# A change to a kernel

A Trainium2 kernel in Tile for eight cores. Each change is traced through the code before it is run; then its result is given, and at the end why.

## The inputs

From the reference program:

~~~python
kernel_name = 'mk_prb_d1_jaxref_r4_cb0548'
~~~

The reference program's inputs, by name, type and shape, before any split over the cores:

~~~text
L0_attn_hidden_states: bfloat16 [2, 4096, 256]
L0_attn_W_in: bfloat16 [256, 1288]
L0_attn_conv_w: bfloat16 [768, 4]
L0_attn_conv_b: bfloat16 [768]
L0_attn_dt_bias: bfloat16 [8]
L0_attn_A_log: bfloat16 [8]
L0_attn_D: bfloat16 [8]
L0_attn_rms_w: bfloat16 [512]
L0_attn_W_out: bfloat16 [512, 256]
L0_attn_ln_g: bfloat16 [256]
L0_attn_ln_b: bfloat16 [256]
L0_ffn_weight: bfloat16 [256, 256]
L0_ffn_aux_weight1: bfloat16 [256, 256]
L0_ffn_aux_weight2: bfloat16 [256, 256]
L0_ffn_bias: bfloat16 [256]
~~~

## The kernel

This version passes the check below.

~~~python
import numpy as np
import concourse.bass as bass
from concourse import mybir
from concourse.replica_groups import get_cc_xor_peer_info
F32 = mybir.dt.float32
BF16 = mybir.dt.bfloat16
ACT = mybir.ActivationFunctionType
ALU = mybir.AluOpType
ET = mybir.EngineType
PSUM = bass.MemoryType.PSUM
P = 128
NC = 8
T = P * NC
DM = 256
NH = 8
EPS = 1e-5
def input_shard_spec():
    return {"L0_attn_hidden_states": ("core_a", ("core_b", "hbm"), None)}
def bc(ap, axis, n):
    return ap.unsqueeze(axis).to_broadcast(
        list(ap.shape[:axis]) + [n] + list(ap.shape[axis:])
    )
def heads(ap):
    return ap.rearrange("p (t q two) -> p t q two", t=4, two=2)
def per_head(ap):
    return ap.rearrange("p (t two) -> p t two", two=2).unsqueeze(2).to_broadcast([ap.shape[0], 4, 64, 2])
def kernel(tc, ins, outs):
    nc = tc.nc
    out = outs[0]
    pfx = "L0_attn_"
    hs = ins[pfx + "hidden_states"][:, :, :].rearrange("b t d -> (b t) d")
    w_in = ins[pfx + "W_in"]
    ecs_dram = nc.dram_tensor("ecs_dram", [64, P], BF16)
    import contextlib
    with contextlib.ExitStack() as st:
        cp = st.enter_context(tc.sbuf_pool(name="cp", bufs=1))
        wk = st.enter_context(tc.sbuf_pool(name="wk", bufs=2))
        ps_big = st.enter_context(tc.psum_pool(name="ps_big", bufs=3))
        ps_st = st.enter_context(tc.psum_pool(name="ps_st", bufs=2))
        ps_sm = st.enter_context(tc.psum_pool(name="ps_sm", bufs=2))
        ps_ms = st.enter_context(tc.psum_pool(name="ps_ms", bufs=1))
        srecv = cp.tile([P, 3, 528], BF16, name="srecv")
        stail = cp.tile([P, 3, 16], BF16, name="stail")
        recv = cp.tile([P, 7, NC, DM], BF16, name="recv")
        halo = cp.tile([P, DM], BF16, name="halo")
        hrest = cp.tile([P, DM], BF16, name="hrest")
        nc.vector.memset(halo[:], 0.0)
        nc.vector.memset(srecv[:], 0.0)
        nc.vector.memset(srecv[:, :, 512:528].bitcast(F32), 1.0)
        cc = st.enter_context(
            tc.collective(
                replica_groups=[list(range(8))],
                shared_outs=[srecv[:], stail[:], recv[:], halo[:], hrest[:]],
                sems=2 + NC,
            )
        )
        nc.scalar.preload_act_table_set("natural_log_exp_and_others")
        x_sb = cp.tile([P, NC, DM], BF16, name="x_sb")
        xv = hs.rearrange("(c p) d -> p c d", p=P)
        nc.sync.dma_start(out=x_sb[:, 0:4, :], in_=xv[:, 0:4, :])
        nc.sync.dma_start(out=x_sb[:, 4:8, :], in_=xv[:, 4:8, :])
        convw = cp.tile([P, 6, 2, 4], BF16, name="convw")
        cwv = ins[pfx + "conv_w"][:, :].rearrange("(t b c) k -> c t b k", b=2, c=64)
        w_sb = cp.tile([P, 2, 1288], BF16, name="w_sb")
        wv = w_in[:, :].rearrange("(k p) n -> p k n", p=P)
        for sh in range(2):
            nc.scalar.dma_start(out=convw[64 * sh:64 * sh + 64], in_=cwv)
        nc.scalar.dma_start(out=w_sb[:, :, 512:1288], in_=wv[:, :, 512:1288])
        b_bc = cp.tile([P, DM], BF16, name="b_bc")
        nc.sync.dma_start(out=b_bc[:], in_=ins[pfx + "ln_b"][:].unsqueeze(0).to_broadcast([P, DM]))
        ffw = cp.tile([P, 3, 2, DM], BF16, name="ffw")
        for i, nm in enumerate(["L0_ffn_weight", "L0_ffn_aux_weight1", "L0_ffn_aux_weight2"]):
            nc.sync.dma_start(out=ffw[:, i], in_=ins[nm][:, :].rearrange("(k p) n -> p k n", p=P))
        alog = cp.tile([P, NH], BF16, name="alog")
        nc.sync.dma_start(out=alog[:], in_=ins[pfx + "A_log"][:].unsqueeze(0).to_broadcast([P, NH]))
        dtb = cp.tile([P, NH], BF16, name="dtb")
        nc.sync.dma_start(out=dtb[:], in_=ins[pfx + "dt_bias"][:].unsqueeze(0).to_broadcast([P, NH]))
        convb = cp.tile([P, 2], BF16, name="convb")
        nc.sync.dma_start(out=convb[:], in_=ins[pfx + "conv_b"][512:768].rearrange("(t p) -> p t", p=P))
        cbx = cp.tile([P, 512], BF16, name="cbx")
        nc.vector.memset(cbx[:], 0.0)
        for r in (0, 32):
            nc.sync.dma_start(out=cbx[r:r + 1, :], in_=ins[pfx + "conv_b"][0:512].unsqueeze(0))
        dsb = cp.tile([P, NH], BF16, name="dsb")
        nc.sync.dma_start(out=dsb[:], in_=ins[pfx + "D"][:].unsqueeze(0).to_broadcast([P, NH]))
        nc.sync.dma_start(out=w_sb[:, :, 0:512], in_=wv[:, :, 0:512])
        wo_sb = cp.tile([P, 4, DM], BF16, name="wo_sb")
        nc.sync.dma_start(out=wo_sb[:], in_=ins[pfx + "W_out"][:, :].rearrange("(k p) n -> p k n", p=P))
        rmsw = cp.tile([P, 4], BF16, name="rmsw")
        nc.sync.dma_start(out=rmsw[:], in_=ins[pfx + "rms_w"][:].rearrange("(t p) -> p t", p=P))
        g_bc = cp.tile([P, DM], BF16, name="g_bc")
        nc.sync.dma_start(out=g_bc[:], in_=ins[pfx + "ln_g"][:].unsqueeze(0).to_broadcast([P, DM]))
        fbias = cp.tile([P, DM], BF16, name="fbias")
        nc.vector.memset(fbias[:], 0.0)
        for r in (0, 32):
            nc.sync.dma_start(out=fbias[r:r + 1, :], in_=ins["L0_ffn_bias"][:].unsqueeze(0))
        ones = cp.tile([P, P], BF16, name="ones")
        nc.vector.memset(ones[:], 1.0)
        ident = cp.tile([P, P], BF16, name="ident")
        nc.gpsimd.affine_select(out=ident[:], in_=ones[:], pattern=[[-1, P]], compare_op=ALU.is_equal,
                                fill=0.0, base=0, channel_multiplier=1)
        triu = cp.tile([P, P], BF16, name="triu")
        nc.gpsimd.affine_select(out=triu[:], in_=ones[:], pattern=[[1, P]], compare_op=ALU.is_ge,
                                fill=0.0, base=0, channel_multiplier=-1)
        slow = cp.tile([P, P], BF16, name="slow")
        nc.gpsimd.affine_select(out=slow[:], in_=ones[:], pattern=[[-1, P]], compare_op=ALU.is_gt,
                                fill=0.0, base=0, channel_multiplier=1)
        e0 = cp.tile([P, P], BF16, name="e0")
        for r in (0, 32):
            nc.gpsimd.affine_select(out=e0[r:r + 32, :], in_=ones[r:r + 32, :], pattern=[[0, P]],
                                    compare_op=ALU.is_equal, fill=0.0, base=0, channel_multiplier=1)
        inv512 = cp.tile([P, 1], BF16, name="inv512")
        nc.vector.memset(inv512[:], 1.0 / 512.0)
        epsc = cp.tile([P, 1], F32, name="epsc")
        nc.vector.memset(epsc[:], EPS)
        dident = cp.tile([P, NH, P], BF16, name="dident")
        warm = ps_ms.tile([P, 512], F32, name="warm", tag="ms")
        wrhs = cp.tile([P, 512], BF16, name="wrhs")
        nc.vector.memset(wrhs[:], 0.0)
        for i in range(10):
            nc.tensor.matmul(warm[:], lhsT=ones[:], rhs=wrhs[:], start=True, stop=True)
        st.enter_context(tc.manual_schedule(engines={ET.Activation, ET.DVE, ET.PE, ET.Pool}))
        for arm in tc.SwitchCoreId([ET.Pool], n=128):
            q = arm.logical % 4
            q2 = (q + 1) % 4
            peer = get_cc_xor_peer_info(arm.logical, q ^ q2, node_id_4=arm.node_id_4)
            cc.remote_dma(halo[:] if q2 else hrest[:], x_sb[:, NC - 1, :], remote_sem=cc.sems[1 + NC], pid=peer.peer_pid,
                          routing_id=peer.peer_routing_id, dma_engine_mask=peer.peer_dma_mask)
            x = q ^ ((q - 1) % 4)
            inc = bin(get_cc_xor_peer_info(arm.logical ^ x, x, node_id_4=arm.node_id_4).peer_dma_mask).count("1")
            cc.wait_inc(cc.sems[1 + NC], inc, acquire=[halo[:]])
        st6 = cp.tile([P, NC + 1, 6], F32, name="st6")
        mv = cp.tile([P, NC + 1, 2], F32, name="mv")
        rstd = cp.tile([P, NC + 1], F32, name="rstd")
        nbias = cp.tile([P, NC + 1], F32, name="nbias")
        xn = cp.tile([P, NC + 1, DM], BF16, name="xn")
        xnT = cp.tile([P, 2, T], BF16, name="xnT")
        xnTh = cp.tile([P, 2, 4], BF16, name="xnTh")
        slot = [0, 1, 2, 3, 5, 6, 7, 8, 4]
        def rows(c):
            return slice(0, P)
        def x_of(c):
            return halo[:] if c == NC else x_sb[:, c, :]
        def ln_norm(eng, c):
            i, r = slot[c], rows(c)
            if eng is nc.scalar:
                eng.activation(xn[:, c, :], x_sb[:, c, :], ACT.Identity, bias=nbias[:, i:i + 1], scale=rstd[:, i:i + 1])
            else:
                eng.tensor_scalar(out=xn[r, c, :], in0=x_of(c), scalar1=mv[r, i, 0:1],
                                  scalar2=rstd[r, i:i + 1], op0=ALU.subtract, op1=ALU.mult)
        def ln_bn(c):
            nc.vector.bn_stats(out=st6[rows(c), slot[c], :], in_=x_of(c))
        def ln_aggr(c):
            nc.vector.bn_aggr(out=mv[rows(c), slot[c], :], in_=st6[rows(c), slot[c], :])
        def ln_rstd(lo, hi):
            nc.scalar.activation(rstd[:, lo:hi], mv[:, lo:hi, 1], ACT.Ln, bias=epsc[:])
            nc.scalar.activation(rstd[:, lo:hi], rstd[:, lo:hi], ACT.Exp, scale=-0.5)
        def ln_nbias(lo):
            i = slot[lo]
            nc.vector.scalar_tensor_tensor(out=nbias[:, i + 3:i + 4], in0=mv[:, i + 3:i + 4, 0], scalar=-1.0,
                                           in1=rstd[:, i + 3:i + 4], op0=ALU.mult, op1=ALU.mult)
        def xn_tr(hf, k):
            pt = ps_sm.tile([P, 512], BF16, name="pt", tag="sm")
            for j in range(4):
                nc.tensor.transpose(pt[:, j * P:(j + 1) * P], xn[:, hf * 4 + j, k * P:(k + 1) * P], ident[:])
            return pt
        def xn_transpose(hf, between=None):
            for k in range(2):
                if k and between:
                    between()
                pt = ps_sm.tile([P, 512], BF16, name="pt", tag="sm")
                for j in range(4):
                    nc.tensor.transpose(pt[:, j * P:(j + 1) * P], xn[:, hf * 4 + j, k * P:(k + 1) * P], ident[:])
                if k == 0:
                    nc.scalar.copy(xnT[:, k, hf * 512:(hf + 1) * 512], pt[:])
                else:
                    nc.vector.tensor_copy(xnT[:, k, hf * 512:(hf + 1) * 512], pt[:])
        def keep_warm(n, dst=warm):
            for _ in range(n):
                nc.tensor.matmul(dst[:], lhsT=ones[:], rhs=wrhs[:], start=True, stop=True)
        nc.vector.memset(mv[:, 4, :], 1.0)
        aexp = cp.tile([P, NH], F32, name="aexp")
        def ln_pair(c):
            ln_bn(c)
            ln_bn(c + 1)
            ln_aggr(c)
            ln_aggr(c + 1)
            ln_rstd(slot[c], slot[c] + 2)
        ln_pair(0)
        ln_pair(2)
        ln_norm(nc.vector, 0)
        ln_norm(nc.vector, 1)
        ln_nbias(0)
        ln_norm(nc.scalar, 3)
        ln_norm(nc.vector, 2)
        def stats45():
            ln_bn(4)
            ln_bn(5)
            ln_aggr(4)
            ln_aggr(5)
        fT = cp.tile([P, 2, DM], BF16, name="fT")
        uT = cp.tile([P, 2, DM], BF16, name="uT")
        fw = cp.tile([P, 2, DM], BF16, name="fw")
        def ffn_w0():
            ptw = ps_st.tile([P, 2, DM], BF16, name="ptw", tag="st")
            for i in range(2):
                for j in range(2):
                    nc.tensor.transpose(ptw[:, j, i * P:(i + 1) * P], ffw[:, 0, i, j * P:(j + 1) * P], ident[:])
            return ptw
        def ffn_w1():
            pu = ps_big.tile([P, 2, DM], F32, name="pu", tag="big")
            for e in range(2):
                for k in range(2):
                    nc.tensor.matmul(pu[:, e, :], lhsT=ffw[:, 1, k, e * P:(e + 1) * P], rhs=fT[:, k, :],
                                     start=(k == 0), stop=(k == 1))
            return pu
        def ffn_w2():
            pu2 = ps_big.tile([P, 2, DM], F32, name="pu2", tag="big")
            for i in range(2):
                for k in range(2):
                    nc.tensor.matmul(pu2[:, i, :], lhsT=uT[:, k, i * P:(i + 1) * P], rhs=ffw[:, 2, k, :],
                                     start=(k == 0), stop=(k == 1))
            return pu2
        xn_transpose(0, stats45)
        ln_rstd(slot[4], slot[4] + 2)
        ptw = ffn_w0()
        nc.scalar.copy(fT[:], ptw[:])
        cdiag = cp.tile([P, 6, 2, 2, 64], BF16, name="cdiag")
        order = [4, 0, 1, 2, 3]
        for ts in (slice(4, 6), slice(0, 2), slice(2, 4)):
            for sh in range(2):
                pr = slice(64 * sh, 64 * sh + 64)
                nc.gpsimd.affine_select(
                    out=cdiag[pr, ts].rearrange("p t b k c -> p (t b k) c"),
                    in_=convw[pr, ts].rearrange("p t b (k two) -> p (t b k) two", two=2)[:, :, sh:sh + 1].to_broadcast([64, 8, 64]),
                    pattern=[[0, 8], [-1, 64]], compare_op=ALU.is_equal, fill=0.0, base=0, channel_multiplier=1)
        pre = cp.tile([P, 6, T + 4], BF16, name="pre")
        act = cp.tile([P, 2, T], BF16, name="act")
        convbf = cp.tile([P, 2], F32, name="convbf")
        def pre_mm(hf, t, pool=None):
            pp = (pool or ps_big).tile([P, 512], F32, name="pp", tag="st" if pool else "big")
            for k in range(2):
                nc.tensor.matmul(pp[:], lhsT=w_sb[:, k, 512 + t * P:512 + (t + 1) * P],
                                 rhs=xnT[:, k, hf * 512:(hf + 1) * 512], start=(k == 0), stop=(k == 1))
            return pp
        def pre_evac(hf, t, eng, pp):
            dst = pre[:, t, 4 + hf * 512:4 + (hf + 1) * 512]
            if eng is nc.scalar:
                eng.copy(dst, pp[:])
            else:
                eng.tensor_copy(dst, pp[:])
        def pre_proj(hf, t, eng, pool=None):
            pre_evac(hf, t, eng, pre_mm(hf, t, pool))
        stk = cp.tile([P, 6, 2, T + 4], BF16, name="stk")
        def stack(ts, j0, j1, eng=nc.sync):
            for b in range(2):
                for sh in range(2):
                    eng.dma_start(out=stk[64 * sh:64 * sh + 64, ts, b, j0:j1],
                                  in_=pre[64 * b:64 * b + 64, ts, j0 + sh:j1 + sh])
        def conv(hf, t):
            pc = ps_big.tile([P, 512], F32, name="pc", tag="big")
            for p in range(2):
                for b in range(2):
                    nc.tensor.matmul(pc[64 * b:64 * b + 64, :], lhsT=cdiag[:, t, b, p, :],
                                     rhs=stk[:, t, b, 1 + 2 * p + hf * 512:1 + 2 * p + hf * 512 + 512],
                                     start=(p == 0), stop=(p == 1), skip_group_check=True)
            nc.scalar.activation(act[:, t - 4, hf * 512:(hf + 1) * 512], pc[:], ACT.Silu, bias=convbf[:, t - 4:t - 3])
        ecsb = cp.tile([P, NC, NH, P], BF16, name="ecsb")
        xtok = cp.tile([P, NC, 512], BF16, name="xtok")
        xdt = cp.tile([P, NC, 512], BF16, name="xdt")
        btok = cp.tile([P, NC, P], BF16, name="btok")
        sl = cp.tile([P, NC - 1, 512], BF16, name="sl")
        def b_tok(hf):
            pb = ps_sm.tile([P, 512], BF16, name="pb", tag="sm")
            for j in range(4):
                nc.tensor.transpose(pb[:, j * P:(j + 1) * P], act[:, 0, (hf * 4 + j) * P:(hf * 4 + j + 1) * P], ident[:])
            nc.scalar.copy(btok[:, hf * 4:hf * 4 + 4, :].rearrange("p c n -> p (c n)"), pb[:])
        pxs = {}
        def conv_bias(c):
            for i in range(2):
                px = pxs[c + i] = ps_big.tile([P, 512], F32, name="px", tag="big")
                r = slice(32 * i, 32 * i + 32)
                nc.tensor.matmul(px[:], lhsT=e0[r, :], rhs=cbx[r, :], start=True, stop=False, skip_group_check=True)
        def conv_x(c):
            if c % 2 == 0:
                conv_bias(c)
            px = pxs.pop(c)
            for t in range(4):
                for b in range(2):
                    for p in range(2):
                        nc.tensor.matmul(px[:, t * P + 64 * b:t * P + 64 * b + 64],
                                         lhsT=stk[:, t, b, 1 + 2 * p + c * P:1 + 2 * p + (c + 1) * P],
                                         rhs=cdiag[:, t, b, p, :], start=False, stop=(p == 1), skip_group_check=True)
            nc.scalar.activation(xtok[:, c, :].rearrange("p (t q two) -> p t two q", t=4, two=2),
                                 px[:].rearrange("p (t two q) -> p t two q", t=4, two=2), ACT.Silu)
        xfs = {}
        def x_scale(c):
            xf = xfs[c] = wk.tile([P, 512], BF16, name="xf", bufs=4)
            nc.vector.tensor_tensor(out=heads(xf[:]), in0=heads(xtok[:, c, :]), in1=per_head(fdec[:, c, :]), op=ALU.mult)
            nc.gpsimd.tensor_tensor(out=heads(xdt[:, c, :]), in0=heads(xtok[:, c, :]), in1=per_head(dt[:, c, :]),
                                    op=ALU.mult)
        sds = {}
        def state_decay(c):
            sds[c] = wk.tile([P, 512], BF16, name="sd")
            nc.vector.tensor_tensor(out=heads(sds[c][:]), in0=heads(sl[:, c - 1, :]), in1=per_head(dec[:, c, :]),
                                    op=ALU.mult)
        def state_mm(c):
            pst = psts[c] = ps_st.tile([P, 512], F32, name="pst", tag="st")
            nc.tensor.matmul(pst[:], lhsT=btok[:, c, :], rhs=xfs.pop(c)[:], start=True, stop=True)
        def state_add(c):
            pst = psts.pop(c)
            if c == 0:
                nc.scalar.copy(sl[:, 0, :], pst[:])
                return
            sn = sl[:, c, :] if c < NC - 1 else ssend[:, 0:512]
            nc.vector.tensor_tensor(out=sn, in0=sds.pop(c)[:], in1=pst[:], op=ALU.add)
        psts = {}
        def state_chunk(c):
            state_mm(c)
            state_add(c)
        zs = cp.tile([P, 4, T], BF16, name="zs")
        def z_proj(hf, t, pool=None):
            pz = (pool or ps_sm).tile([P, 512], F32, name="pz", tag="big" if pool else "sm")
            for k in range(2):
                nc.tensor.matmul(pz[:], lhsT=w_sb[:, k, t * P:(t + 1) * P], rhs=xnT[:, k, hf * 512:(hf + 1) * 512],
                                 start=(k == 0), stop=(k == 1))
            nc.scalar.activation(zs[:, t, hf * 512:(hf + 1) * 512], pz[:], ACT.Silu)
        ths = {}
        tsum = cp.tile([P, NC, DM], BF16, name="tsum")
        pfs = {}
        def ffn_bias(c):
            for i in range(2):
                pf = pfs[c + 2 * i] = ps_sm.tile([P, 2, DM], F32, name="pf", tag="sm")
                r = slice(32 * i, 32 * i + 32)
                nc.tensor.matmul(pf[:], lhsT=e0[r, :], rhs=bc(fbias[r, :], 1, 2), start=True, stop=False,
                                 skip_group_check=True)
        def ffn(c):
            if c % 4 == 0:
                ffn_bias(c)
            pf = pfs.pop(c)
            for j in range(2):
                for k in range(2):
                    nc.tensor.matmul(pf[:, j, :], lhsT=xnT[:, k, (c + j) * P:(c + j + 1) * P], rhs=fw[:, k, :],
                                     start=False, stop=(k == 1), skip_group_check=True)
            th = wk.tile([P, 2, DM], BF16, name="th", bufs=4)
            nc.scalar.activation(th[:], pf[:], ACT.Tanh)
            ths[c] = th
        def t_add(c, eng):
            eng.tensor_tensor(out=tsum[:, c:c + 2], in0=tsum[:, c:c + 2], in1=ths.pop(c)[:], op=ALU.add)
        gm = cp.tile([P, NC, P], BF16, name="gm")
        cdec = ecsb
        pgs = {}
        def g_half(hf):
            pg = pgs[hf] = ps_ms.tile([P, 4, P], F32, name="pg", tag="ms")
            for j in range(4):
                c = hf * 4 + j
                nc.tensor.matmul(pg[:, j, :], lhsT=act[:, 0, c * P:(c + 1) * P], rhs=act[:, 1, c * P:(c + 1) * P],
                                 start=True, stop=True)
        def gm_half(hf):
            nc.vector.tensor_tensor(out=gm[:, hf * 4:hf * 4 + 4, :], in0=pgs.pop(hf)[:], in1=bc(triu[:], 1, 4), op=ALU.mult)
        def c_decay(c, eng=nc.vector):
            eng.tensor_tensor(out=cdec[:, c], in0=ecsb[:, c], in1=bc(act[:, 1, c * P:(c + 1) * P], 1, NH),
                                    op=ALU.mult)
        rmsf = cp.tile([P, 4], F32, name="rmsf")
        woc = cp.tile([P, 4, DM], BF16, name="woc")
        wst = cp.tile([P, 4, 6], F32, name="wst")
        wmv = cp.tile([P, 4, 2], F32, name="wmv")
        def wstats():
            nc.vector.tensor_copy(rmsf[:], rmsw[:])
            nc.vector.tensor_copy(convbf[:], convb[:])
            for t in range(4):
                nc.vector.bn_stats(out=wst[:, t, :], in_=wo_sb[:, t, :])
            for t in range(4):
                nc.vector.bn_aggr(out=wmv[:, t, :], in_=wst[:, t, :])
        def wapply():
            for t in range(4):
                nc.vector.tensor_scalar(out=woc[:, t, :], in0=wo_sb[:, t, :], scalar1=wmv[:, t, 0:1],
                                        scalar2=rmsf[:, t:t + 1], op0=ALU.subtract, op1=ALU.mult)
        A, V = nc.scalar, nc.vector
        pre_proj(0, 0, A)
        ln_pair(6)
        ln_bn(NC)
        ln_aggr(NC)
        ln_rstd(4, 5)
        ln_norm(nc.vector, 4)
        ln_norm(nc.vector, 5)
        ln_nbias(4)
        ln_norm(nc.scalar, 7)
        ln_norm(nc.vector, 6)
        ln_norm(nc.vector, NC)
        pre_proj(0, 1, A)
        p02 = pre_mm(0, 2)
        p03 = pre_mm(0, 3, ps_st)
        p04 = pre_mm(0, 4, ps_st)
        pts = [xn_tr(1, k) for k in range(2)]
        pth = ps_ms.tile([P, 2, P], BF16, name="pth", tag="ms")
        for k in range(2):
            nc.tensor.transpose(pth[:, k, :], xn[:, NC, k * P:(k + 1) * P], ident[:])
        pre_evac(0, 2, V, p02)
        nc.scalar.copy(xnT[:, 0, 512:1024], pts[0][:])
        def tadd(c, eng):
            return eng.tensor_tensor(out=tsum[:, c], in0=x_sb[:, c, :], in1=b_bc[:], op=ALU.add)
        tc.keep_in_program_order(tadd(6, nc.vector))
        nc.vector.tensor_copy(xnTh[:, :, 0:3], pth[:, :, P - 3:P])
        php = ps_ms.tile([P, 6, 4], F32, name="php", tag="ms")
        for t in range(6):
            for k in range(2):
                nc.tensor.matmul(php[:, t, 0:3], lhsT=w_sb[:, k, 512 + t * P:512 + (t + 1) * P], rhs=xnTh[:, k, 0:3],
                                 start=(k == 0), stop=(k == 1))
        nc.scalar.copy(xnT[:, 1, 512:1024], pts[1][:])
        pre_evac(0, 3, V, p03)
        nc.vector.tensor_copy(pre[:, :, 1:4], php[:, :, 0:3])
        stack(slice(0, 4), 1, 515)
        for c in range(NC - 2):
            tadd(c, nc.gpsimd)
        nc.scalar.activation(aexp[:], alog[:], ACT.Exp)
        dtp = ps_sm.tile([P, NC, NH], F32, name="dtp", tag="sm")
        for c in range(NC):
            for k in range(2):
                nc.tensor.matmul(dtp[:, c, :], lhsT=xnT[:, k, c * P:(c + 1) * P], rhs=w_sb[:, k, 1280:1288],
                                 start=(k == 0), stop=(k == 1))
        dtr = cp.tile([P, NC, NH], F32, name="dtr")
        nc.vector.tensor_tensor(out=dtr[:], in0=dtp[:], in1=bc(dtb[:], 1, NC), op=ALU.add)
        dta = cp.tile([P, NC * NH], F32, name="dta")
        dtf = dtr[:].rearrange("p c h -> p (c h)")
        nc.vector.scalar_tensor_tensor(out=dta[:], in0=dtf, scalar=-1.0, in1=dtf, op0=ALU.mult, op1=ALU.min)
        tc.keep_in_program_order(tadd(7, nc.vector))
        pre_evac(0, 4, A, p04)
        nc.scalar.activation(dta[:], dta[:], ACT.Exp)
        nc.scalar.activation(dta[:], dta[:], ACT.Ln, bias=1.0)
        p14 = pre_mm(1, 4)
        p10 = pre_mm(1, 0)
        p11 = pre_mm(1, 1)
        pre_evac(1, 0, A, p10)
        dt = cp.tile([P, NC, NH], BF16, name="dt")
        nc.vector.scalar_tensor_tensor(out=dta[:], in0=dtf, scalar=0.0, in1=dta[:], op0=ALU.max, op1=ALU.add)
        dA = cp.tile([P, NC, NH], BF16, name="dA")
        nc.vector.scalar_tensor_tensor(out=dA[:], in0=dta[:].rearrange("p (c h) -> p c h", h=NH), scalar=-1.0,
                                       in1=bc(aexp[:], 1, NC), op0=ALU.mult, op1=ALU.mult)
        dAtri = cp.tile([P, NC, NH, P], BF16, name="dAtri")
        def tri(c):
            nc.gpsimd.affine_select(out=dAtri[:, c], in_=bc(dA[:, c, :], 2, P), pattern=[[0, NH], [1, P]],
                                    compare_op=ALU.is_ge, fill=0.0, base=0, channel_multiplier=-1)
        def seg_exp(c, halves=(0, 1), pool=None, tag="big"):
            for i in halves:
                seg = (pool or ps_big).tile([P, 4, P], F32, name="seg", tag=tag)
                nc.tensor.matmul(seg[:], lhsT=slow[:], rhs=dAtri[:, c, 4 * i:4 * i + 4, :], start=True, stop=True)
                nc.scalar.activation(dAtri[:, c, 4 * i:4 * i + 4, :], seg[:], ACT.Exp)
        tri(0)
        pre_evac(1, 4, V, p14)
        stack(4, 1, 1027)
        tri(1)
        dAf = dA[:].rearrange("p c h -> p (c h)")
        cums = ps_sm.tile([P, 5, 64], F32, name="cums", tag="sm")
        nc.tensor.matmul(cums[:, 0, :], lhsT=slow[:], rhs=dAf, start=True, stop=True)
        nc.tensor.matmul(cums[:, 1, :], lhsT=ones[:], rhs=dAf, start=True, stop=True)
        for c in range(NC):
            nc.tensor.matmul(cums[:, 2, c * NH:64], lhsT=ones[:], rhs=bc(dA[:, c, :], 1, NC - c), start=(c == 0),
                             stop=(c == NC - 1), skip_group_check=True)
        nc.tensor.matmul(cums[0:64, 3:5, :], lhsT=dAf, rhs=triu[:], start=True, stop=True)
        pu = ffn_w1()
        pre_evac(1, 1, A, p11)
        decs = cp.tile([P, 3, NC, NH], BF16, name="decs")
        nc.scalar.activation(decs[:].rearrange("p a c h -> p (a c h)"), cums[:, 0:3, :].rearrange("p a n -> p (a n)"),
                             ACT.Exp)
        dec, cumd = decs[:, 1], decs[:, 2]
        ecs = cp.tile([64, P], BF16, name="ecs")
        nc.scalar.activation(ecs[:], cums[0:64, 3:5, :].rearrange("p a n -> p (a n)"), ACT.Exp)
        etot = cp.tile([P, NH], F32, name="etot")
        nc.scalar.activation(etot[:], cums[:, 2, 56:64], ACT.Exp)
        seg_exp(0, (0,), ps_ms, "ms")
        seg_exp(0, (1,), ps_sm, "sm")
        p12 = pre_mm(1, 2, ps_st)
        nc.vector.tensor_copy(dt[:].rearrange("p c h -> p (c h)"), dta[:])
        fdec = cp.tile([P, NC, NH], BF16, name="fdec")
        nc.vector.tensor_tensor(out=fdec[:].rearrange("p c h -> p (c h)"), in0=decs[:, 0].rearrange("p c h -> p (c h)"),
                                in1=dta[:], op=ALU.mult)
        ssend = cp.tile([P, 528], BF16, name="ssend")
        nc.vector.tensor_copy(ssend[:, 512:528].bitcast(F32), etot[:])
        for c in range(2, NC):
            tri(c)
        nc.gpsimd.affine_select(out=dident[:], in_=bc(dsb[:], 2, P), pattern=[[0, NH], [-1, P]],
                                compare_op=ALU.is_equal, fill=0.0, base=0, channel_multiplier=1)
        def ecs_load(c):
            tc.keep_in_program_order(
                nc.sync.dma_start(out=ecsb[:, c:c + 4].rearrange("p c h l -> p (c h l)"),
                                  in_=ecs_dram[c * NH:(c + 4) * NH, :].rearrange("a b -> (a b)").unsqueeze(0)
                                  .to_broadcast([P, 4 * NH * P])))
        nc.sync.dma_start(out=ecs_dram[:, :], in_=ecs[:])
        nc.vector.tensor_copy(uT[:], pu[:])
        pre_evac(1, 2, V, p12)
        seg_exp(1, (0,), ps_sm, "sm")
        seg_exp(1, (1,), ps_st, "st")
        pu2 = ffn_w2()
        nc.vector.tensor_copy(fw[:], pu2[:])
        p13 = pre_mm(1, 3, ps_st)
        pre_evac(1, 3, V, p13)
        stack(slice(0, 4), 515, 1027)
        nc.scalar.preload_act_table_set("silu_and_others")
        conv_x(0)
        wstats()
        pre_proj(0, 5, V, ps_st)
        pre_proj(1, 5, V, ps_st)
        stack(5, 1, 1027)
        ecs_load(0)
        ecs_load(4)
        conv(0, 4)
        conv_x(1)
        x_scale(0)
        wapply()
        conv(1, 4)
        b_tok(0)
        conv_x(2)
        x_scale(1)
        state_chunk(0)
        conv_x(3)
        state_decay(1)
        x_scale(2)
        state_chunk(1)
        b_tok(1)
        conv_x(4)
        state_decay(2)
        x_scale(3)
        state_chunk(2)
        conv(0, 5)
        conv_x(5)
        state_decay(3)
        x_scale(4)
        state_chunk(3)
        g_half(0)
        conv_x(6)
        state_decay(4)
        x_scale(5)
        state_chunk(4)
        conv(1, 5)
        conv_x(7)
        state_decay(5)
        x_scale(6)
        state_chunk(5)
        c_decay(7, nc.gpsimd)
        x_scale(7)
        state_decay(6)
        z_proj(0, 0)
        gm_half(0)
        state_chunk(6)
        z_proj(0, 1, ps_big)
        state_decay(7)
        c_decay(0)
        state_mm(7)
        z_proj(0, 2, ps_big)
        state_add(7)
        g_half(1)
        gm_half(1)
        z_proj(0, 3, ps_big)
        def decay_mul(c):
            nc.vector.tensor_tensor(out=dAtri[:, c], in0=dAtri[:, c], in1=bc(gm[:, c, :], 1, NH), op=ALU.mult)
        for arm in tc.SwitchCoreId([ET.Pool], n=128):
            rank = arm.logical % 8
            q = rank % 4
            inc = 0
            for q2 in [*range(q), *range(q + 1, 4)]:
                peer = get_cc_xor_peer_info(arm.logical, q ^ q2, node_id_4=arm.node_id_4)
                dst, src = (srecv[:, q, :], ssend[:]) if q2 > q else (stail[:, q - 1, :], ssend[:, 512:528])
                cc.remote_dma(dst, src, remote_sem=cc.sems[0], pid=peer.peer_pid,
                              routing_id=peer.peer_routing_id, dma_engine_mask=peer.peer_dma_mask)
                peer_l = arm.logical ^ q ^ q2
                inc += bin(get_cc_xor_peer_info(peer_l, q ^ q2, node_id_4=arm.node_id_4).peer_dma_mask).count("1")
            cc.wait_inc(cc.sems[0], inc, acquire=[srecv[:]])
        c_decay(6, nc.gpsimd)
        ffn(0)
        z_proj(1, 0, ps_big)
        decay_mul(0)
        ffn(2)
        z_proj(1, 1, ps_big)
        c_decay(1)
        decay_mul(1)
        c_decay(2)
        ffn(4)
        z_proj(1, 2, ps_big)
        ffn(6)
        z_proj(1, 3, ps_big)
        for c in (0, 2, 4):
            t_add(c, nc.gpsimd)
        nc.scalar.preload_act_table_set("natural_log_exp_and_others")
        pos = {}
        mss = {}
        hcs = {}
        obuf = cp.tile([P, NC, DM], BF16, name="obuf")
        sI = pre[:].rearrange("p t j -> p (t j)")[:, 0:NC * 512].rearrange("p (c j) -> p c j", c=NC)
        msq = cp.tile([P, NC + 1, 2], F32, name="msq")
        rms = cp.tile([P, NC + 1, 2], F32, name="rms")
        def init_state():
            drx = cp.tile([P, 3, NH], BF16, name="drx")
            nc.vector.tensor_copy(drx[:, 1:3], srecv[:, 1:3, 512:528].bitcast(F32))
            s0 = sI[:, 0, :]
            ta = wk.tile([P, 512], BF16, name="ta", bufs=1)
            nc.vector.tensor_tensor(out=heads(ta[:]), in0=heads(srecv[:, 0, 0:512]), in1=per_head(drx[:, 1]), op=ALU.mult)
            nc.vector.tensor_tensor(out=ta[:], in0=ta[:], in1=srecv[:, 1, 0:512], op=ALU.add)
            nc.vector.tensor_tensor(out=heads(ta[:]), in0=heads(ta[:]), in1=per_head(drx[:, 2]), op=ALU.mult)
            nc.vector.tensor_tensor(out=s0, in0=ta[:], in1=srecv[:, 2, 0:512], op=ALU.add)
        def carry(eng, c, full=False):
            eng.tensor_tensor(out=heads(sI[:, c, :]), in0=heads(sI[:, 0, :]), in1=per_head(cumd[:, c - 1]), op=ALU.mult)
            if full:
                eng.tensor_tensor(out=sI[:, c, :], in0=sI[:, c, :], in1=sl[:, c - 1, :], op=ALU.add)
        pys, yqs = {}, {}
        def y_out(c, h):
            return pys[c][64 * (h % 2):64 * (h % 2) + 64, h // 2, :]
        def y_skip(c):
            pys[c] = ps_st.tile([P, 4, P], F32, name="py", tag="st")
            for h in range(NH):
                nc.tensor.matmul(y_out(c, h), lhsT=heads(xtok[:, c, :])[:, h // 2, :, h % 2], rhs=dident[:, h, :],
                                 start=(h < 2), stop=False, skip_group_check=True)
        def y_local(c):
            for h in range(NH):
                nc.tensor.matmul(y_out(c, h), lhsT=heads(xdt[:, c, :])[:, h // 2, :, h % 2], rhs=dAtri[:, c, h, :],
                                 start=False, stop=True, skip_group_check=True)
        def y_prev(c):
            for h in range(NH):
                nc.tensor.matmul(y_out(c, h), lhsT=heads(sl[:, c - 1, :])[:, h // 2, :, h % 2], rhs=cdec[:, c, h, :],
                                 start=False, stop=True, skip_group_check=True)
        def y_state(c):
            for h in range(NH):
                nc.tensor.matmul(y_out(c, h), lhsT=heads(sI[:, c, :])[:, h // 2, :, h % 2], rhs=cdec[:, c, h, :],
                                 start=False, stop=True, skip_group_check=True)
        def y_mul(c):
            y = wk.tile([P, 4, P], BF16, name="y")
            nc.vector.tensor_tensor(out=y[:], in0=pys.pop(c)[:], in1=zs[:, :, c * P:(c + 1) * P], op=ALU.mult)
            ysq = wk.tile([P, 4, P], BF16, name="ysq")
            yqs[c] = y, ysq
        def y_sq(c):
            y, ysq = yqs[c]
            if 5 <= c < NC - 1:
                nc.gpsimd.tensor_tensor(out=ysq[:], in0=y[:], in1=y[:], op=ALU.mult)
            else:
                nc.scalar.activation(ysq[:], y[:], ACT.Square)
        def y_gate(c):
            y_mul(c)
            y_sq(c)
        def out_proj(c):
            y = yqs[c][0]
            last = c == NC - 1
            pt1 = (ps_big if last else ps_sm).tile([P, 512], F32, name="po1", tag="big" if last else "sm")
            pos[c], mss[c] = po, ms = pt1[:, 0:DM], pt1[:, DM:DM + 1]
            for t in range(4):
                nc.tensor.matmul(po, lhsT=y[:, t, :], rhs=woc[:, t, :], start=(t == 0), stop=(t == 3))
        def mean_sq(c):
            ysq = yqs.pop(c)[1]
            for t in range(4):
                nc.tensor.matmul(mss[c], lhsT=ysq[:, t, :], rhs=inv512[:], start=(t == 0), stop=(t == 3))
        def norms(c):
            lo, hi = (0 if c < NC else 1), (2 if c else 1)
            if c < NC:
                nc.vector.tensor_copy(msq[:, c, 0:1], mss.pop(c))
            if c:
                hsq = wk.tile([P, DM], BF16, name="hsq", bufs=1)
                nc.scalar.activation(hsq[:], hcs[c - 1][:], ACT.Square, scale=1.0 / 16.0, accum_out=msq[:, c, 1:2])
            nc.scalar.activation(rms[:, c, lo:hi], msq[:, c, lo:hi], ACT.Ln, bias=epsc[:])
            nc.scalar.activation(rms[:, c, lo:hi], rms[:, c, lo:hi], ACT.Exp, scale=-0.5)
        def norm_1(c):
            nc.vector.tensor_copy(msq[:, c, 0:1], mss.pop(c))
            nc.scalar.activation(rms[:, c, 0:1], msq[:, c, 0:1], ACT.Ln, bias=epsc[:])
            nc.scalar.activation(rms[:, c, 0:1], rms[:, c, 0:1], ACT.Exp, scale=-0.5)
        def norm_2(c):
            hsq = wk.tile([P, DM], BF16, name="hsq", bufs=1)
            nc.scalar.activation(hsq[:], hcs[c][:], ACT.Square, scale=1.0 / 16.0, accum_out=msq[:, c + 1, 1:2])
            nc.scalar.activation(rms[:, c + 1, 1:2], msq[:, c + 1, 1:2], ACT.Ln, bias=epsc[:])
            nc.scalar.activation(rms[:, c + 1, 1:2], rms[:, c + 1, 1:2], ACT.Exp, scale=-0.5)
        def norm_h(c):
            hcs[c] = wk.tile([P, DM], BF16, name="hc", bufs=4)
            nc.vector.scalar_tensor_tensor(out=hcs[c][:], in0=pos.pop(c), scalar=rms[:, c, 0:1],
                                           in1=xn[:, c, :], op0=ALU.mult, op1=ALU.add)
        def norm_c(c):
            uu = wk.tile([P, DM], BF16, name="uu")
            nc.vector.scalar_tensor_tensor(out=uu[:], in0=hcs[c][:], scalar=rms[:, c + 1, 1:2], in1=g_bc[:],
                                           op0=ALU.mult, op1=ALU.mult)
            eng = nc.gpsimd if 1 <= c < 3 else nc.vector
            eng.tensor_tensor(out=obuf[:, c, :], in0=uu[:], in1=tsum[:, c, :], op=ALU.add)
        def send(cs):
            for arm in tc.SwitchCoreId([ET.Pool], n=128):
                rank = arm.logical % 8
                if rank:
                    peer = get_cc_xor_peer_info(arm.logical, rank, node_id_4=arm.node_id_4)
                    for c in cs:
                        cc.remote_dma(recv[:, rank - 1, c, :], obuf[:, c, :], remote_sem=cc.sems[1 + c],
                                      pid=peer.peer_pid, routing_id=peer.peer_routing_id,
                                      dma_engine_mask=peer.peer_dma_mask)
        y_skip(0)
        y_local(0)
        init_state()
        y_state(0)
        seg_exp(2)
        y_skip(1)
        y_local(1)
        y_prev(1)
        carry(nc.vector, 1)
        for c in range(3, NC):
            carry(nc.gpsimd, c, c < 7)
        y_gate(0)
        y_state(1)
        carry(nc.vector, 2)
        c_decay(3)
        y_gate(1)
        decay_mul(2)
        c_decay(4)
        t_add(6, nc.vector)
        for i in range(NC - 2):
            if i:
                y_skip(i + 1)
                if i == 1:
                    y_prev(i + 1)
                y_state(i + 1)
                y_local(i + 1)
            out_proj(i)
            if i:
                norms(i - 1)
                y_gate(i + 1)
            if i + 3 < NC:
                seg_exp(i + 3)
            mean_sq(i)
            if i == NC - 3:
                norm_1(i)
            if i:
                decay_mul(i + 2)
                if i == NC - 3:
                    norm_c(i - 2)
                norm_h(i - 1)
            if i == 1:
                c_decay(5)
            if 2 <= i < NC - 3:
                norm_c(i - 2)
            if i >= 2:
                send([i - 2])
        y_skip(7)
        y_prev(7)
        y_state(7)
        y_local(7)
        out_proj(6)
        mean_sq(6)
        norm_2(4)
        y_gate(7)
        norm_h(5)
        norm_1(6)
        norm_c(4)
        send([4])
        out_proj(7)
        mean_sq(7)
        norm_2(5)
        norm_h(6)
        norm_1(7)
        norm_c(5)
        send([5])
        norm_2(6)
        norm_h(7)
        norm_c(6)
        send([6])
        norm_2(7)
        norm_c(7)
        send([7])
        ov = out[:, :, :].rearrange("b t d -> (b t) d").rearrange("(r c p) d -> p r c d", r=8, p=P)
        for arm in tc.SwitchCoreId([ET.Pool, ET.SP], n=128):
            rank = arm.logical % 8
            base = arm.logical - rank
            if rank == 0:
                inc = sum(
                    bin(get_cc_xor_peer_info(base + r, r, node_id_4=arm.node_id_4).peer_dma_mask).count("1")
                    for r in range(1, 8)
                )
                own = 0
                for c in range(NC):
                    while own < min(NC, c + 1 + (c >= 3)):
                        nc.sync.dma_start(out=ov[:, 0, own, :], in_=obuf[:, own, :])
                        own += 1
                    cc.wait_inc(cc.sems[1 + c], inc, acquire=[recv[:, :, c, :]])
                    nc.sync.dma_start(out=ov[:, 1:8, c, :], in_=recv[:, :, c, :])
~~~

## The check

Each version is built for the chip and then run in the instruction-level simulator with its race detector on. The run must end, and the outputs must be finite and agree with the reference within bounds. A version can fail by a data race, a semaphore race, a deadlock, NaN or inf, wrong values, a read of memory that it has not written, or a refusal by the build. The simulator fills memory that was never written with NaN and refuses most reads of bytes that still belong to an earlier tile. Tile gives a tile its slot at its first write; tiles of one tag take their slots in the order in which the code first writes them, while other ready work may be reordered; a deadlock over slots is found when the kernel is built. The race detector takes semaphore waits and drains, with what follows from them, as order. Queue order serves between TensorE's matmuls and transposes, except in the row-tile case below; on another engine it does not order a compute instruction's write after an earlier compute instruction's read, whatever the distance. It also counts as data races, when nothing orders them, two engines on one PSUM bank and 32-partition quadrant, reads included; two matmuls from different row tiles of one tiling mode into one bank and quadrant; and two Pool instructions in which different Q7 cores both read or both write the same 16 partitions, the cores being counted from each operand's start partition. A wait on an engine's compute instruction covers its earlier compute instructions. Most reads of SBUF or PSUM bytes last written under another tensor's name are refused, padding included.

## Change 1, to the kernel above

~~~diff
--- before.py
+++ after.py
@@ -82,6 +82,8 @@
         for r in (0, 32):
             nc.sync.dma_start(out=cbx[r:r + 1, :], in_=ins[pfx + "conv_b"][0:512].unsqueeze(0))
         dsb = cp.tile([P, NH], BF16, name="dsb")
+        cb_bc = cp.tile([P, 512], BF16, name="cb_bc")
+        nc.sync.dma_start(out=cb_bc[:], in_=ins[pfx + "conv_b"][0:512].unsqueeze(0).to_broadcast([P, 512]))
         nc.sync.dma_start(out=dsb[:], in_=ins[pfx + "D"][:].unsqueeze(0).to_broadcast([P, NH]))
         nc.sync.dma_start(out=w_sb[:, :, 0:512], in_=wv[:, :, 0:512])
         wo_sb = cp.tile([P, 4, DM], BF16, name="wo_sb")
@@ -282,7 +284,7 @@
                 r = slice(32 * i, 32 * i + 32)
                 nc.tensor.matmul(px[:], lhsT=e0[r, :], rhs=cbx[r, :], start=True, stop=False, skip_group_check=True)
         def conv_x(c):
-            if c % 2 == 0:
+            if c == 0:
                 conv_bias(c)
             px = pxs.pop(c)
             for t in range(4):
@@ -293,6 +295,9 @@
                                          rhs=cdiag[:, t, b, p, :], start=False, stop=(p == 1), skip_group_check=True)
             nc.scalar.activation(xtok[:, c, :].rearrange("p (t q two) -> p t two q", t=4, two=2),
                                  px[:].rearrange("p (t two q) -> p t two q", t=4, two=2), ACT.Silu)
+            if 1 <= c < NC - 1:
+                pxs[c + 1] = ps_big.tile([P, 512], F32, name="px", tag="big")
+                nc.scalar.copy(pxs[c + 1][:], cb_bc[:])
         xfs = {}
         def x_scale(c):
             xf = xfs[c] = wk.tile([P, 512], BF16, name="xf", bufs=4)
@@ -499,35 +504,34 @@
         nc.scalar.preload_act_table_set("silu_and_others")
         conv_x(0)
         wstats()
+        conv(0, 4)
+        conv_x(1)
+        x_scale(0)
         pre_proj(0, 5, V, ps_st)
         pre_proj(1, 5, V, ps_st)
         stack(5, 1, 1027)
         ecs_load(0)
         ecs_load(4)
-        conv(0, 4)
-        conv_x(1)
-        x_scale(0)
-        wapply()
-        conv(1, 4)
         b_tok(0)
         conv_x(2)
         x_scale(1)
         state_chunk(0)
+        wapply()
         conv_x(3)
+        x_scale(2)
         state_decay(1)
-        x_scale(2)
         state_chunk(1)
-        b_tok(1)
+        conv(1, 4)
         conv_x(4)
         state_decay(2)
         x_scale(3)
         state_chunk(2)
-        conv(0, 5)
+        b_tok(1)
         conv_x(5)
         state_decay(3)
         x_scale(4)
         state_chunk(3)
-        g_half(0)
+        conv(0, 5)
         conv_x(6)
         state_decay(4)
         x_scale(5)
@@ -537,8 +541,9 @@
         state_decay(5)
         x_scale(6)
         state_chunk(5)
+        g_half(0)
+        x_scale(7)
         c_decay(7, nc.gpsimd)
-        x_scale(7)
         state_decay(6)
         z_proj(0, 0)
         gm_half(0)
~~~

### Trace

1. The hunks in order:
   - Tile `cb_bc` [128, 512] BF16 is added in `cp` (1024 bytes per partition), with a broadcast DMA of `conv_b[0:512]`.
   - `conv_bias(c)` runs only at c == 0.
   - At the end of `conv_x(c)`, for c = 1..6, a new `px` (tag "big") is written by `nc.scalar.copy` from `cb_bc`.
   - `conv(0,4)`, `conv_x(1)` and `x_scale(0)` move ahead of the two `pre_proj(.,5)`, `stack(5)` and the `ecs_load`s.
   - `wapply`, `conv(1,4)`, `b_tok(1)`, `conv(0,5)`, `g_half(0)`, `x_scale(2)` and `x_scale(7)` move.

2. Space. With tiles rounded to 32 bytes:
   - Through `hrest`: 3168+96+28672+512+512 = 32960.
   - Through `fbias`: 50144. Through `wrhs`: 54560. Through `cdiag`: 69920.
   - `pre` (12352), `act`, `convbf` and `stk` (24672) give 111072.
   - `ecsb` to `tsum` gives 165344. `gm` to `dA` gives 170368. `dAtri` to `ssend` gives 188608.
   - `obuf`, `msq`, `rms` and `drx` give 192960.
   - `wk` holds xf 4096, sd 2048, th 4096, ta 1024, y 2048, ysq 2048, hsq 512, hc 2048, uu 1024 = 18944. The sum is 211904.
   - With `cb_bc` it is 212928. The Trainium skill's SBUF page gives about 208 KiB usable, and 208 KiB is 212992. That leaves 64 bytes, so it fits on this count, with a thin margin that a hidden constant could use up.

3. Operands. `nc.scalar.copy(pxs[c + 1][:], cb_bc[:])` reads BF16 SBUF and writes F32 PSUM, 512 columns, one bank. ScalarE may write PSUM with a 4-byte dtype. `cb_bc` is written whole by its DMA, and Tile makes the copy wait for it.

4. Do the matmuls add to the copied bias? They use `start=False`. The Trainium skill's PSUM page says ScalarE writes neither set nor clear `has_written`: a matmul without the start flag adds where the bit is set and overwrites where it is clear. So each bank's last matmul user decides.

5. Big slots, three, taken in turn:
   - (0,0), (0,1), (0,2) take 0, 1, 2; p14, p10, p11 take 0, 1, 2.
   - pu takes 0 and pu2 takes 1.
   - px0 takes 2, px1 takes 0, pc(0,4) takes 1.
   - px2 takes 2, px3 takes 0, px4 takes 1, pc(1,4) takes 2.
   - px5 takes 0, px6 takes 1, pc(0,5) takes 2, px7 takes 0, pc(1,5) takes 1.

6. pu and pu2 are the dangerous predecessors. Their second half starts with `start=(k == 0)`, which clears the whole bank, so columns 0-255 end with clear bits. Slot 0 is then rewritten by px1, whose bias matmul covers all 512 columns on 128 partitions. Slot 1 is rewritten by pc(0,4), covering both 64-partition halves. Both happen before any copied px uses those slots.

7. First trip, px2 in slot 2: px0's bias matmul set all its bits, so p=0 and p=1 both add onto the bias. Middle trip, px4 in slot 1: pc(0,4) set all columns on all quadrants. Last trip, px7 in slot 0: px5's start=False matmuls left bits set. No start matmul clears a live px, since a pc sits in another bank. A different slot choice could reach a pu2 bank, but the printed lines do not show one.

8. Values. `e0` broadcast row `cbx[r]` to every partition, and `cb_bc` holds the same row on every partition in the same column order. c = 7 makes no further tile, and `pxs.pop` finds 2..7.

9. Could the held px deadlock the tag? Before `conv(1,4)` only px4 is held, then pc(1,4) is live. The same holds at `conv(0,5)` with px6 and `conv(1,5)` with px7. At most two of three slots are needed, and px0/px1 with pc(0,4) need exactly three, as `pu` and `pu2` are evacuated earlier.

10. Moved reads:
    - `convbf` comes from `wstats()`, before `conv(0,4)`.
    - `b_tok(0)` follows `conv(0,4)`. `b_tok(1)` follows `conv(1,4)` and precedes `state_chunk(4)`.
    - `g_half(0)` follows both `conv(.,5)`, which follow `stack(5, ...)`.
    - `state_decay(1)` still follows `state_chunk(0)`.
    - `c_decay(7)` follows `conv(1,5)` and `ecs_load(4)`.
    - The xf tag has at most three live of four.

11. Bank conflicts. Copy, matmuls and Silu on one px share a tile, so Tile puts semaphores between ScalarE and TensorE. Slot reuse waits on the previous tile's release, which covers the earlier Silu read before the copy. Of the px tiles, only px0 and px1 use different 32-row tiles, in different banks.

12. The riskiest access is the accumulate onto ScalarE-written px. It closes through bits left by px0, px1 and pc(0,4), with `start=False` thereafter. The 64-byte space margin is the next risk, and a clear-bit bank would give wrong values. The forecast is a pass.

Verdict before the run: it passes the check (chance of passing: 70 in 100).

### Result

The version was refused by the build.

~~~text
ValueError: Not enough space for pool "wk" with 18.5 kb per partition, max_allocated=0 in MemoryType.SB. There was 18.40625 kb per partition left
Pool allocated at kernel.py:54
~~~

## Trying a fix

The message says that pool "wk" wants 18.5 kb, 18944 bytes per partition, while 18.40625 kb, 18848 bytes, are left: 96 bytes too few. Step 2 counts "wk" at the same 18944 but expects 64 bytes to spare; its 193984 bytes for `cp` plus the 18848 left make 212832, so 160 bytes of its 212992 are taken by something it did not count. The line that sets the fault off is `cb_bc = cp.tile([P, 512], BF16, name="cb_bc")`, 1024 bytes; without it 928 would be spare. A repair has to free at least 96 bytes. `cbx` holds the same bias row at partitions 0 and 32 and is read only by `conv_bias`. `cb_bc` holds that row everywhere, so it can serve there, and `cbx` can go without shrinking any working buffer.

~~~diff
--- before.py
+++ after.py
@@ -78,8 +78,4 @@
         convb = cp.tile([P, 2], BF16, name="convb")
         nc.sync.dma_start(out=convb[:], in_=ins[pfx + "conv_b"][512:768].rearrange("(t p) -> p t", p=P))
-        cbx = cp.tile([P, 512], BF16, name="cbx")
-        nc.vector.memset(cbx[:], 0.0)
-        for r in (0, 32):
-            nc.sync.dma_start(out=cbx[r:r + 1, :], in_=ins[pfx + "conv_b"][0:512].unsqueeze(0))
         dsb = cp.tile([P, NH], BF16, name="dsb")
         cb_bc = cp.tile([P, 512], BF16, name="cb_bc")
@@ -283,5 +279,5 @@
                 px = pxs[c + i] = ps_big.tile([P, 512], F32, name="px", tag="big")
                 r = slice(32 * i, 32 * i + 32)
-                nc.tensor.matmul(px[:], lhsT=e0[r, :], rhs=cbx[r, :], start=True, stop=False, skip_group_check=True)
+                nc.tensor.matmul(px[:], lhsT=e0[r, :], rhs=cb_bc[r, :], start=True, stop=False, skip_group_check=True)
         def conv_x(c):
             if c == 0:
~~~

Dropping `cbx` frees 1024 bytes, so "wk" should find 19872 for its 18944. `e0` is one only in the first row of each 32-row group, so the bias matmul still picks a single row; the other rows are finite and multiply zeros. The remaining risk is a fault hidden by the refusal: a copied `px` in a bank whose bits `pu` or `pu2` left partly clear, or a slot deadlock. With slots taken in turn, neither arises, so a pass is likelier. Chance of passing: 80 in 100.

The patched version passed the check.

The run confirms that with `cbx` gone `wk` fits and the bias matmuls can read `cb_bc`; it was not run on a chip. The patch cures the fault and gives up no part of the change. It does not show what takes the 160 bytes: the try's "taken by something it did not count" is an inference, and a lower limit would read alike. Step 10 counts three live xf tiles of four, so `bufs=3` is another place to look, untried.

## Why change 1 failed

The message gives the rule that decides the case: all slots of a pool must fit in what the pools opened before it leave of each partition. `cp` is opened first and has `bufs=1`, so each of its tiles takes its bytes for the whole kernel and lessens what `wk` finds. Before the change, `cp` lacked `cb_bc` and `wk` had room to spare.

On a chip. The build refuses this version, so no program exists and nothing reaches a chip.

The trace in hindsight. Step 2 went wrong, in its conclusion "so it fits on this count". Its sums hold: 192960 before the new tile and 18944 for `wk`, 212928 in all with `cb_bc`. The 64 bytes are right against 212992, but the page says about 208 KiB, and the step took an approximate figure as an exact ceiling. It noted that a hidden constant "could use up" the margin, yet step 12 ranked that risk below the accumulate and forecast a pass. The printed code could show that `cb_bc` left almost nothing, though not the 160 bytes by which the count was off.

Step 5's slot rotation is an assumption, since Tile allocates from a free pool. Step 9's "need exactly three" is loose: the Silu of px0 is issued before `conv(0, 4)`, so px0 need not be held then. The risk that step 12 ranked first, matmuls accumulating on a ScalarE-written bank, stays in the patched version and passed there; other slot orders were not run.

To carry over. When a change adds a persistent SBUF tile to a kernel already near the limit, add up every pool in bytes and treat a margin of a few hundred bytes or less under the approximate 208 KiB as unproven until the build accepts it; here the count was off by 160 bytes. Check too whether an existing tile, such as `cbx` here, holds the same data, so that one tile can serve both uses.
